# A change to a kernel

A Trainium2 kernel in raw Bass. Each change is traced through the code before it is run; then its result is given, and at the end why.

## The reference

~~~python
import numpy as np
import jax
import jax.numpy as jnp
def _softmax(x, axis=-1):
    return jax.nn.softmax(x, axis=axis)
def _gelu(x):
    return jax.nn.gelu(x, approximate=True)
def _silu(x):
    return jax.nn.silu(x)
def _sigmoid(x):
    return jax.nn.sigmoid(x)
def _layernorm(x, axis=-1, eps=1e-05):
    m = jnp.mean(x, axis=axis, keepdims=True)
    v = jnp.var(x, axis=axis, keepdims=True)
    return (x - m) / jnp.sqrt(v + eps)
def _scatter_add(tgt, idx, src, axis=0):
    return tgt.at[idx].add(src)
def _segment_sum(src, seg, n):
    return jax.ops.segment_sum(src, seg, n)
kernel_name = 'mk_gnn_resnorm_d1_gnn_r8_f0331b'
def setup_inputs(seed: int=0):
    np.random.seed(seed)
    _w = jnp.asarray
    def _rec_inputs():
        import jax
        import jax.numpy as jnp
        _gk = jax.random.key(seed)
        x = -0.0002117 + 1 * jax.random.normal(jax.random.fold_in(_gk, 1), (6250, 512), jnp.float32)
        _s = jax.random.randint(jax.random.fold_in(_gk, 2), (50000,), 0, 6250, jnp.int32)
        _d = jax.random.randint(jax.random.fold_in(_gk, 3), (50000,), 0, 6250, jnp.int32)
        _loop = jnp.arange(6250, dtype=jnp.int32)
        src = jnp.concatenate([_s, _d, _loop])
        dst = jnp.concatenate([_d, _s, _loop])
        _o = jnp.argsort(dst, stable=True)
        src = src[_o]
        dst = dst[_o]
        return (x, src, dst)
    x, src, dst = _rec_inputs()
    def _L0_gnn_setup():
        import jax, jax.numpy as jnp
        import numpy as np
        N, D = (6250, 512)
        E = 50000
        P_POW, M_SCALE, EPS = (2, 2, 1e-10)
        def _layer_norm(x, gamma, beta, eps=1e-05):
            mu = jnp.mean(x, axis=-1, keepdims=True)
            var = jnp.mean(jnp.square(x - mu), axis=-1, keepdims=True)
            return (x - mu) * jax.lax.rsqrt(var + eps) * gamma + beta
        def _former(Q, V):
            Q = jax.nn.relu(_layer_norm(Q, 1.0, 0.0))
            H = jnp.sum(Q, axis=1, keepdims=True) ** P_POW
            m = (jnp.max(H) - jnp.min(H)) * M_SCALE
            H = jnp.pi / (2.0 * m) * H
            cosQ = Q * jnp.cos(H)
            sinQ = Q * jnp.sin(H)
            out = cosQ @ (cosQ.T @ V) + sinQ @ (sinQ.T @ V)
            norm = cosQ @ jnp.sum(cosQ, axis=0)[:, None] + sinQ @ jnp.sum(sinQ, axis=0)[:, None] + EPS
            return out / norm
        def _gcn(x, edge_index, Wg, bg):
            loop = jnp.arange(N, dtype=edge_index.dtype)
            src = jnp.concatenate([edge_index[0], loop])
            dst = jnp.concatenate([edge_index[1], loop])
            deg = jax.ops.segment_sum(jnp.ones_like(src, dtype=x.dtype), dst, num_segments=N)
            dinv = jax.lax.rsqrt(jnp.maximum(deg, 1e-12))
            coef = (dinv[src] * dinv[dst])[:, None]
            xw = x @ Wg
            return jax.ops.segment_sum(xw[src] * coef, dst, num_segments=N) + bg
        key = jax.random.key(seed)
        ks = jax.random.split(key, 10)
        s = 1.0 / np.sqrt(D)
        return {'x': jax.random.normal(ks[0], (N, D), dtype=jnp.float32), 'edge_index': jax.random.randint(ks[1], (2, E), 0, N, dtype=jnp.int64), 'Wq': jax.random.uniform(ks[2], (D, D), jnp.float32, -s, s), 'bq': jax.random.uniform(ks[3], (D,), jnp.float32, -s, s), 'Wv': jax.random.uniform(ks[4], (D, D), jnp.float32, -s, s), 'bv': jax.random.uniform(ks[5], (D,), jnp.float32, -s, s), 'Wg': jax.random.uniform(ks[6], (D, D), jnp.float32, -s, s), 'bg': jax.random.uniform(ks[7], (D,), jnp.float32, -s, s), 'gamma': jnp.ones((D,), jnp.float32), 'beta': jnp.zeros((D,), jnp.float32)}
    _L0_gnn_all = _L0_gnn_setup()
    _L0_gnn_in = {k: v for k, v in _L0_gnn_all.items() if k in ('Wq', 'bq', 'Wv', 'bv', 'Wg', 'bg', 'gamma', 'beta')}
    del _L0_gnn_all
    return {'x': x, 'src': src, 'dst': dst, 'L0_gnn_Wq': _L0_gnn_in['Wq'], 'L0_gnn_bq': _L0_gnn_in['bq'], 'L0_gnn_Wv': _L0_gnn_in['Wv'], 'L0_gnn_bv': _L0_gnn_in['bv'], 'L0_gnn_Wg': _L0_gnn_in['Wg'], 'L0_gnn_bg': _L0_gnn_in['bg'], 'L0_gnn_gamma': _L0_gnn_in['gamma'], 'L0_gnn_beta': _L0_gnn_in['beta']}
def reference(x, src, dst, L0_gnn_Wq, L0_gnn_bq, L0_gnn_Wv, L0_gnn_bv, L0_gnn_Wg, L0_gnn_bg, L0_gnn_gamma, L0_gnn_beta):
    import jax
    import jax.numpy as jnp
    def _L0_gnn_ref(x, edge_index, Wq, bq, Wv, bv, Wg, bg, gamma, beta):
        import jax, jax.numpy as jnp
        import numpy as np
        N, D = (6250, 512)
        E = 50000
        P_POW, M_SCALE, EPS = (2, 2, 1e-10)
        def _layer_norm(x, gamma, beta, eps=1e-05):
            mu = jnp.mean(x, axis=-1, keepdims=True)
            var = jnp.mean(jnp.square(x - mu), axis=-1, keepdims=True)
            return (x - mu) * jax.lax.rsqrt(var + eps) * gamma + beta
        def _former(Q, V):
            Q = jax.nn.relu(_layer_norm(Q, 1.0, 0.0))
            H = jnp.sum(Q, axis=1, keepdims=True) ** P_POW
            m = (jnp.max(H) - jnp.min(H)) * M_SCALE
            H = jnp.pi / (2.0 * m) * H
            cosQ = Q * jnp.cos(H)
            sinQ = Q * jnp.sin(H)
            out = cosQ @ (cosQ.T @ V) + sinQ @ (sinQ.T @ V)
            norm = cosQ @ jnp.sum(cosQ, axis=0)[:, None] + sinQ @ jnp.sum(sinQ, axis=0)[:, None] + EPS
            return out / norm
        def _gcn(x, edge_index, Wg, bg):
            loop = jnp.arange(N, dtype=edge_index.dtype)
            src = jnp.concatenate([edge_index[0], loop])
            dst = jnp.concatenate([edge_index[1], loop])
            deg = jax.ops.segment_sum(jnp.ones_like(src, dtype=x.dtype), dst, num_segments=N)
            dinv = jax.lax.rsqrt(jnp.maximum(deg, 1e-12))
            coef = (dinv[src] * dinv[dst])[:, None]
            xw = x @ Wg
            return jax.ops.segment_sum(xw[src] * coef, dst, num_segments=N) + bg
        Q = jax.nn.relu(x @ Wq + bq)
        V = x @ Wv + bv
        out = _former(Q, V) + _gcn(x, edge_index, Wg, bg) + V
        out = _layer_norm(out, gamma, beta)
        out = jax.nn.relu(out)
        return out
    edge_index = jnp.stack([src, dst])
    x = _layernorm(x + _L0_gnn_ref(x, edge_index, L0_gnn_Wq, L0_gnn_bq, L0_gnn_Wv, L0_gnn_bv, L0_gnn_Wg, L0_gnn_bg, L0_gnn_gamma, L0_gnn_beta), axis=-1)
    return x
_drawn_inputs = setup_inputs
def setup_inputs(seed=0):
    import zlib
    import numpy as np
    out = dict(_drawn_inputs(seed))
    spreads = {'L0_gnn_gamma': (1.0, 0.2), 'L0_gnn_beta': (0.0, 0.1)}
    factors = {}
    for name, (base, spread) in spreads.items():
        noise = np.random.default_rng([zlib.crc32(name.encode()), seed]).standard_normal(out[name].shape)
        drawn = base * np.exp(spread * noise) if base else spread * noise
        out[name] = jnp.asarray(drawn.astype(out[name].dtype))
    for name, factor in factors.items():
        out[name] = (out[name] * factor).astype(out[name].dtype)
    return out
~~~

## The kernel

This version passes the check below. Parts that the changes do not touch are left out, as marked.

~~~python
from contextlib import ExitStack
import numpy as np
import concourse.bass as bass
from concourse import mybir
F32 = mybir.dt.float32
F32R = mybir.dt.float32r
F16 = mybir.dt.float16
BF16 = mybir.dt.bfloat16
I32 = mybir.dt.int32
U32 = mybir.dt.uint32
U16 = mybir.dt.uint16
ALU = mybir.AluOpType
ACT = mybir.ActivationFunctionType
AX = mybir.AxisListType
P = 128
LEAD = 18
# ... lines 17 to 28 left out
def build_layer(nc, x, src, dst, Wq, bq, Wv, bv, Wg, bg, gamma, beta, out):
    N, D = x.shape
    E = src.shape[0]
    B = D // P
    TILES = -(-N // P)
    FULL = N // P
    TAIL = N - FULL * P
    CHUNKS = -(-E // P)
    GROUPS = -(-CHUNKS // P)
    GROUP, STAIRS = 9, 4
    HOTS = GROUP - STAIRS
    HIST_TILES = -(-CHUNKS // (3 * GROUP))
    SCALED = HIST_TILES + 4
    PER_TILE = 18
# ... lines 43 to 49 stand in the diff
    LN_EPS = 1e-5
    NORM_EPS = 1e-10
# ... lines 52 to 54 left out
    STEPS = TILES * PER_TILE
# ... lines 56 to 71 left out
    with ctx:
        def sb(name, shape, dt):
            return ctx.enter_context(nc.sbuf_tensor(name, shape, dt))
# ... lines 75 to 81 left out
        pairs = sb("pairs", [P, PAIRS, PAIR], F32)
        operands = sb("operands", [P, 8, D], F32R)
        stage = sb("stage", [P, 6, D], F32)
        combine = sb("combine", [P, D], F32)
        bias = sb("bias", [P, 2, D], F32)
        extra_row = sb("extra_row", [P, PAIR], F32)
        extra_hot = sb("extra_hot", [P, P], BF16)
        extra_index = sb("extra_index", [P, 1], U32)
        extra_dst = sb("extra_dst", [P, 1], F32)
        src_cols = sb("src_cols", [P, COLS], U16)
        dst_cols = sb("dst_cols", [P, COLS], F32)
        index_slots = sb("index_slots", [P, 2 * PER_TILE], U32)
        one_hot = sb("one_hot", [P, HOT, P], BF16)
# ... lines 95 to 106 stand in the diff
        row_sum = sb("row_sum", [P, TILES], F32)
        schedule = sb("schedule", [1, 3 * TILES], I32)
# ... lines 109 to 114 left out
        small = sb("small", [P, 16], F32)
        first_node = sb("first_node", [P, TILES], F32)
# ... lines 117 to 123 stand in the diff
        part = lambda n, w=COLS: nodes[:, n * COLS:n * COLS + w]
        dst_nat = part(0).bitcast(I32)
        src_nat = part(1).bitcast(I32)
        src_f = part(2)
        dst_i = part(3).bitcast(I32)
        mod_i = part(4).bitcast(I32)
        div_i = part(5).bitcast(I32)
        bias_raw = nodes[:, 12 * D:13 * D]
        neg = nodes[:, 40 * D:40 * D + COLS]
        degrees = nodes[:, 42 * D:42 * D + P]
        late = 44 * D
        dst_f = nodes[:, late:late + COLS]
        dst_mod = nodes[:, late + COLS:late + 2 * COLS]
        misc = nodes[:, late + 2 * COLS:late + 2 * COLS + 600]
        undo = nodes[:, late + 2 * COLS + 600:late + 2 * COLS + 600 + P]
        chunk_id = misc[:, 0:GROUPS]
# ... lines 140 to 145 left out
        stair_edge = combine[:, 0:3 * HIST_TILES * STAIRS]
        dst_div = extra_row[:, :].bitcast(BF16)[:, 0:COLS]
# ... lines 148 to 155 left out
        iota_bf = sb("iota_bf", [P, P], BF16)
        zero_bf = sb("zero_bf", [P, P], BF16)
        UNIT_AT, STAIR_AT = 0, 64
        raws = [nodes[:, (32 + n * B) * D:(32 + (n + 1) * B) * D].rearrange("p (k n) -> p k n", n=D)
                for n in range(3)]
        g_hi, g_lo = (gathered[:, n * B * D:(n + 1) * B * D].rearrange("p (b d) -> p b d", d=D) for n in range(2))
        row_ring = [gathered[:, n * PAIR:(n + 1) * PAIR] for n in range(RING)]
        def halves(row):
            return row[:, 0:D // 2].bitcast(F16), row[:, D // 2:D].bitcast(F16)
        def scale_of(row):
            return row[:, D:D + 1]
        def pairs_until(t):
            return 0 if t < SCALED else min(t - 3, (7 * (t - SCALED + 1)) // 2) if t < TILES else TILES
# ... lines 169 to 180 stand in the diff
            return ap[:, t * w:(t + 1) * w] if isinstance(t, int) else ap[:, bass.ds(t * w, w)]
        def dram_rows(ap, t, r):
# ... lines 183 to 190 left out
        def column(ap, c):
            return ap[:, c:c + 1] if isinstance(c, int) else ap[:, bass.ds(c, 1)]
# ... lines 193 to 201 stand in the diff
            "q_kept", "angle_ready", "cos_sin_ready", "m_summed", "m_hi", "moment_ready",
            "moment_hi", "sums_kept", "sums_turned", "cs_rounded", "o_products", "o_hi", "o_norm_ready", "o_stats1", "o_squared1", "o_squared2",
            "o_final", "o_scaled2", "dve_chain", "edges_f", "ident_ready", "raw_split",
            "edges_turned", "edges_kept", "limits_ready", "limits_turned", "ranges_ready",
            "ranges_turned", "schedule_ready", "dst_staged", "bins_used", "bins_ready", "g_x_split",
# ... lines 207 to 210 left out
            "affine_linked", "o_factors_linked", "g_raw_loaded", "q_raw_loaded", "v_raw_loaded",
# ... lines 212 to 224 left out
        def wait_apart(eng, semaphore, value):
            value = eng.to_reg(value) if not isinstance(value, int) else value
            eng.wait_ge(s["setup_done"], 1)
            eng.wait_ge(semaphore, value)
# ... lines 229 to 255 left out
        def in_flight(begin, tiles, q):
            for t in range(tiles):
                if 0 <= q - begin(t) <= DRAIN:
# ... lines 259 to 275 stand in the diff
                    sp.wait_ge(s["degrees_summed"], 1)
                else:
                    sp.wait_ge(s["g_x_turned"], freed(t, 2 if t < WIDE + 2 else 4))
# ... lines 279 to 287 stand in the diff
            sp.dma_start(bias[:, 0, :], row(bq)).then_inc(s["bias_loaded"], 16)
            sp.dma_start(bias[:, 1, :], row(bv)).then_inc(s["bias_loaded"], 16)
            sp.dma_start(bias_raw, row(bg)).then_inc(s["bias_loaded"], 16)
            def xt_view(t):
                return dram_rows(turned_x, t, P).rearrange("p (l d) -> p l d", d=D)
            def xt_store(t):
                sp.wait_ge(s["g_x_split"], done(t))
                both = plain(operands[:, :, :]).rearrange("p (l n) d -> p l n d", l=2)[:, :, t % 4, :]
                sp.dma_start(xt_view(t), both).then_inc(xt_stored[t % 4], 16)
            def table_store(t):
                sp.wait_ge(s["pair_split"], t + 1)
                sp.dma_start(dram_rows(table, t, P), pairs[:, t % PAIRS, :]).then_inc(pair_stored[t % PAIRS], 16)
            def x_load(t, j):
                sp.wait_ge(s["q_summed"], done(nth(FULL - QV_RING + j)) if t < QV_RING else freed(nth(t), QV_RING))
                both = plain(operands[:, :, :]).rearrange("p (l n) d -> p l n d", l=2)[:, :, 1 + j, :]
                sp.dma_start(both, xt_view(t)).then_inc(x_loaded[j], 16)
# ... lines 304 to 314 left out
            for n in range(4):
                sp.wait_ge(xt_stored[n], 16 * len(range(n, QV_TILES, 4)))
# ... lines 317 to 320 left out
            for n in range(PAIRS):
                sp.wait_ge(pair_stored[n], 16 * len(range(n, TILES, PAIRS)))
            def own_load(seq):
                sp.wait_ge(s["own_added"], freed(seq, 1))
                sp.dma_start(own_rows, dram_rows(table, seq, P)).then_inc(s["own_loaded"], 16)
            def combine_load(seq):
                sp.wait_ge(s["combined_stored"], seq * 16)
                sp.dma_start(combine[:, :], dram_rows(values, seq, P)).then_inc(s["combine_loaded"], 16)
            def v_load(g, t):
                sp.wait_ge(s["m_split"], freed(g, 2))
                sp.dma_start(stage[:, g % 2, :], dram_rows(values, t, P)).then_inc(mv_loaded[g % 2], 16)
            def combined_load(n):
                sp.wait_ge(o_stored[n % 4], n // 4 * 16)
                sp.wait_ge(s["combined_stored"], n * 16 + 16)
                sp.dma_start(stage[:, 2 + n % 4, :], dram_rows(combined, n, P)).then_inc(oc_loaded[n % 4], 16)
            def out_x_load(n, r):
                sp.wait_ge(s["o_stats2"], freed(n, 2))
                sp.dma_start(stage[0:r, n % 2, :], dram_rows(x, n, r)).then_inc(ox_loaded[n % 2], 16)
            for q in range(-HEAD, STEPS):
# ... lines 340 to 342 left out
                if q >= 0 and k == 8:
                    sp.wait_ge(v_stored[v_slot(seq)], 16 * (v_stores_before(seq) + 1))
# ... lines 345 to 348 left out
                if q == ANGLES:
                    for t in (FULL - 1, FULL, QV_TILES - 3, QV_TILES - 2, QV_TILES - 1):
                        sp.wait_ge(v_stored[v_slot(t)], 16 * (v_stores_before(t) + 1))
                    sp.wait_ge(s["v_kept"], done(TILES - 1))
                    sp.wait_ge(s["q_biased"], done(TILES - 1))
                    sp.dma_start(bias[:, 1, :], row(bg)).then_inc(s["rows_bias_loaded"], 16)
                    sp.dma_start(bias[:, 0, :], row(gamma)).then_inc(s["rows_bias_loaded"], 16)
# ... lines 356 to 362 left out
                if q == OUT_AT:
                    sp.wait_ge(s["moment_split"], 8)
                    sp.dma_start(bias[:, 1, :], row(beta)).then_inc(s["rows_bias_loaded"], 16)
# ... lines 366 to 369 left out
                        out_x_load(n, rows_of(n))
            for n in range(4):
# ... lines 372 to 379 stand in the diff
            pool.affine_select(out=ident[:, :], in_=ident[:, :], compare_op=ALU.not_equal, fill=1.0, base=0,
                               pattern=[[-1, P]], channel_multiplier=1).then_inc(s["consts_set"], 1)
            pool.iota(node_id[:, :], pattern=[[1, P]], base=0, channel_multiplier=0,
                      allow_small_or_imprecise_dtypes=True)
            pool.iota(iota_bf[:, :], pattern=[[1, P]], base=0, channel_multiplier=0,
                      allow_small_or_imprecise_dtypes=True)
            pool.iota(chunk_id, pattern=[[P, GROUPS]], base=0, channel_multiplier=1,
                      allow_small_or_imprecise_dtypes=True)
            pool.iota(first_node[:, :], pattern=[[P, TILES]], base=0, channel_multiplier=0,
                      allow_small_or_imprecise_dtypes=True)
# ... lines 390 to 395 stand in the diff
                               pattern=[[-1, P]], channel_multiplier=1).then_inc(s["undo_ready"], 1)
            pool.wait_ge(s["undo_ready"], 2)
            pool.affine_select(out=undo, in_=undo, compare_op=ALU.not_equal, fill=-0.5, base=1,
                               pattern=[[-1, P]], channel_multiplier=1).then_inc(s["undo_ready"], 1)
            pool.wait_ge(s["undo_ready"], 3)
            pool.affine_select(out=undo[:, 0:1], in_=undo[:, 0:1], compare_op=ALU.not_equal, fill=0.5, base=1 - P,
                               pattern=[[-1, 1]], channel_multiplier=1).then_inc(s["undo_ready"], 1)
# ... lines 403 to 407 left out
            def lay_out(seq):
                first = pool.value_load(column(schedule, seq), min_val=0, max_val=CHUNKS - 1)
                surplus = surplus_of(pool, seq)
# ... lines 411 to 416 stand in the diff
                    .then_inc(s["chunk_indexed"], 1)
                return surplus
            def gather_tile(seq, surplus):
                at = seq % 2 * PER_TILE
                pool.wait_ge(s["chunk_indexed"], done(seq))
                following = None
                for k in range(PER_TILE):
# ... lines 424 to 427 left out
                    pool.indirect_dma_start(
                        out=plain(row_ring[k % RING]), out_offset=None, in_=table,
                        in_offset=bass.IndirectOffsetOnAxis(ap=index_slots[:, at + k:at + k + 1], axis=0)
                    ).then_inc(landed[k % RING], 16)
                with pool.If(surplus > 0):
                    first, end = surplus_range(pool, seq)
# ... lines 434 to 440 stand in the diff
                        pool.indirect_dma_start(
                            out=extra_row[:, :], out_offset=None, in_=table,
# ... lines 443 to 450 left out
        def _(act):
            for name in ("g_x_hi", "g_kept", "stairs_ready", "q_rect", "q_root",
                         "q_kept", "m_hi", "o_hi", "o_root1", "o_root2", "o_scaled2"):
                act.sem_inc(s[name], LEAD)
# ... lines 455 to 460 stand in the diff
                x_hi = operands[:, t % 4, :].rearrange("p (b c) -> p b c", c=P)[:, :, 0:r]
# ... lines 462 to 471 left out
            def square(n):
                act.wait_ge(s["g_kept"], done(n))
                act.wait_ge(s["squared"], n)
                act.activation(squares_out, tile_of(nodes, n), ACT.Square, accum_out=column(row_square, n))\
                    .then_inc(s["squared"], 1)
            def pair_hi(n):
                act.wait_ge(s["factors_ready"], factors_for(n))
                act.wait_ge(pair_stored[n % PAIRS], n // PAIRS * 16)
                act.activation(halves(pairs[:, n % PAIRS, :])[0], tile_of(nodes, n), ACT.Copy,
                               scale=column(row_factor, n)).then_inc(s["pair_hi"], 1)
            def stairs(b):
# ... lines 483 to 486 left out
                last.then_inc(s["stairs_ready"], 1)
# ... lines 488 to 498 left out
            def q_normalise(t):
                q, st = q_tile(t), stats[:, nth(t) % 3, :]
                act.wait_ge(s["q_scaled"], done(nth(t)))
                act.activation(q, q, ACT.Relu, scale=st[:, 3:4], bias=st[:, 4:5],
                               accum_out=column(row_sum, t)).then_inc(s["q_kept"], 1)
            def beside_g(u):
                if QV_TILES <= u - 1 < TILES:
                    v_store(u - 1)
                    q_rectify(u - 1)
                if QV_TILES <= u - 2 < TILES:
                    q_root(u - 2)
                if QV_TILES <= u - 3 < TILES:
                    q_normalise(u - 3)
            g_step(0, 0, P)
            g_step(1, 1, P)
            for t in range(0, TILES):
                if t == 0:
                    act.wait_ge(s["columns_ready"], 1)
# ... lines 517 to 527 left out
                if t == 12:
                    act.wait_ge(s["bias_summed"], 1)
# ... lines 530 to 532 left out
                if t == 36:
                    act.wait_ge(s["raw_split"], 1 + 2 * B)
# ... lines 535 to 548 left out
            def store_combined(seq):
                act.wait_ge(s["gcn_combined"], done(seq))
                act.dma_start(dram_rows(combined, seq, P), combine[:, 0:D]).then_inc(s["combined_stored"], 16)
# ... lines 552 to 564 left out
            def o_round(n, slot):
                act.wait_ge(s["o_turned"], done(n))
# ... lines 567 to 623 left out
        def _(dve):
            def linked(name, item, count):
                step = [0]
                def link(ins, apart=False):
                    step[0] += 1
                    ins.then_inc(s[name], 1)
                    if apart:
                        wait_apart(dve, s[name], item * count + step[0])
                    else:
                        dve.wait_ge(s[name], item * count + step[0])
                return link
            link = linked("dve_chain", 0, 0)
            for name in ("g_x_split", "bins_ready", "own_added", "gcn_combined",
                         "v_kept", "q_biased", "q_stats", "q_scaled", "m_split", "o_split", "o_norm_ready",
                         "o_stats1", "o_stats2", "o_final", "chunk_hot"):
# ... lines 639 to 673 stand in the diff
            down = lambda ap: ap.unsqueeze(2).to_broadcast(wide)
            def factors(a, b):
                square, scale, factor = row_square[:, a:b], row_scale[:, a:b], row_factor[:, a:b]
                dve.wait_ge(s["squared"], b)
                link(dve.tensor_tensor(square, square, dinv[:, a:b], ALU.mult))
                link(dve.tensor_tensor(square, square, dinv[:, a:b], ALU.mult))
                link(dve.tensor_scalar(scale.bitcast(I32), square.bitcast(I32), 24, 23,
                                       ALU.arith_shift_right, ALU.arith_shift_left))
                link(dve.tensor_scalar(scale, scale, 2.0 ** 50, 2.0 ** -60, ALU.mult, ALU.max))
                link(dve.reciprocal(factor, scale))
                dve.tensor_tensor(own_scale[:, a:b], scale, dinv[:, a:b], ALU.mult)
                dve.tensor_tensor(factor, factor, dinv[:, a:b], ALU.mult).then_inc(s["factors_ready"], 1)
            def pair_split(n):
                pair = pairs[:, n % PAIRS, :]
                hi, lo = halves(pair)
                dve.wait_ge(s["pair_hi"], n + 1)
# ... lines 690 to 695 stand in the diff
                if 3 <= t < 3 + 4 * B and t % 2:
                    n, b = 1 + (t - 3) // (2 * B), (t - 3) // 2 % B
                    dve.wait_ge(s["raw_rounded"], n + 1)
                    dve.tensor_tensor(weights[:, 2 * n - 1, b, :], raws[n][:, b, :], plain(weights[:, 2 * n - 2, b, :]),
                                      ALU.subtract).then_inc(s["raw_split"], 1)
                if t == HIST_TILES:
                    dve.wait_ge(s["degrees_summed"], 1)
                    dve.tensor_copy(degrees, banks[5][:, 0:P]).then_inc(s["degrees_flat"], 1)
                if t == HIST_TILES + 1:
                    dve.wait_ge(s["degrees_turned"], 1)
                    dve.tensor_scalar(dinv[:, :], banks[6][:, 0:TILES], 1.0, 1e-12, ALU.add, ALU.max)                        .then_inc(s["degrees_kept"], 1)
# ... lines 707 to 747 left out
                if t == 41:
                    link(dve.tensor_tensor(col[0:TILES, 1:2], col[0:TILES, 1:2], col[0:TILES, 2:3], ALU.max))
                    dve.tensor_tensor(col[0:TILES, 3:4], col[0:TILES, 1:2], col[0:TILES, 2:3], ALU.subtract)                        .then_inc(s["ranges_ready"], 1)
# ... lines 751 to 753 left out
                if t == 45:
                    dve.wait_ge(s["schedule_ready"], 1)
                    dve.sem_inc(s["setup_done"], 1)
# ... lines 757 to 766 left out
            def g_split(t, n, r):
# ... lines 768 to 771 left out
                dve.tensor_tensor(x_lo, turned, plain(x_hi), ALU.subtract).then_inc(s["g_x_split"], 1)
            def v_keep(t):
# ... lines 774 to 776 left out
                dve.tensor_tensor(stage[:, 3 + slot, :], banks[2 + t % QV_RING if t < QV_TILES else 5][:, :], bias[:, 1, :],
                                  ALU.add).then_inc(s["v_kept"], 1)
            def q_bias(t):
                dve.wait_ge(s["q_summed"], done(nth(t)))
                dve.tensor_tensor(q_tile(t), banks[5 + t % QV_RING if t < QV_TILES else 0][:, :], bias[:, 0, :],
                                  ALU.add).then_inc(s["q_biased"], 1)
# ... lines 783 to 788 left out
            def q_factors(t):
                st = stats[:, nth(t) % 3, :]
                link = linked("factors_linked", nth(t), 1)
                dve.wait_ge(s["q_root"], done(nth(t)))
# ... lines 793 to 802 stand in the diff
                    q_factors(u - 3)
            g_split(0, 0, P)
            g_split(1, 1, P)
# ... lines 806 to 811 stand in the diff
                    bins(3 * t + 1)
                    bins(3 * t + 2)
                beside_g(t)
                between_tiles(t)
            for n in range(pairs_until(TILES - 2), pairs_until(TILES - 1)):
                pair_split(n)
            for group in FACTOR_GROUPS:
                if group[2] == TILES:
# ... lines 820 to 843 stand in the diff
                dve.wait_ge(s["own_loaded"], seq * 16 + 16)
                link = linked("own_linked", seq, 1)
                hi, lo = halves(own_rows)
                link(dve.scalar_tensor_tensor(combine[:, :], hi, column(own_scale, seq), combine[:, :],
                                              ALU.mult, ALU.add))
                dve.scalar_tensor_tensor(combine[:, :], lo, column(own_scale, seq), combine[:, :],
                                         ALU.mult, ALU.add).then_inc(s["own_added"], 1)
            def extra_chunks(seq, surplus):
                with dve.If(surplus > 0):
                    with dve.Fori(0, surplus):
# ... lines 854 to 860 stand in the diff
                dve.wait_ge(s["own_added"], done(seq))
                dve.wait_ge(s["gcn_summed"], done(seq))
                dve.scalar_tensor_tensor(combine[:, :], gcn_banks[seq % 2][:, :], column(dinv, seq), combine[:, :],
                                         ALU.mult, ALU.add).then_inc(s["gcn_combined"], 1)
# ... lines 865 to 867 left out
            def spread_extremes():
                dve.wait_ge(s["q_kept"], done(TILES - 1))
                link(dve.tensor_tensor(h, row_sum[:, :], row_sum[:, :], ALU.mult))
# ... lines 871 to 873 left out
                dve.tensor_scalar(small[:, 1:2], small[:, 1:2], -1.0, None, ALU.mult).then_inc(s["spread_step"], 1)
            def scale_angles():
# ... lines 876 to 881 left out
                dve.tensor_scalar(small[0:1, 6:7], small[0:1, 5:6], PI, None, ALU.mult).then_inc(s["spread_step"], 1)
            def reduce_angles():
# ... lines 884 to 893 left out
                dve.tensor_scalar(pair[:, :, 0], turns, -1.0, HALF_PI, ALU.mult, ALU.add).then_inc(s["angle_ready"], 1)
            def split_angles():
                dve.wait_ge(s["cs_rounded"], 1)
                dve.tensor_tensor(both_parts[:, :], ident[0:4, 0:2], ident[0:4, 2:4], ALU.add)
                dve.tensor_tensor(cs[:, :, 2:4], pair, plain(cs[:, :, 0:2]), ALU.subtract).then_inc(s["cs_split"], 1)
            def m_split(sweep, t):
# ... lines 900 to 905 left out
                dve.scalar_tensor_tensor(v_lo, stage[:, slot, :], column(cos_sin, t * 2 + sweep),
                                         plain(v_hi), ALU.mult, ALU.subtract).then_inc(s["m_split"], 1)
            def moments(sweep):
# ... lines 909 to 918 left out
                else:
                    dve.wait_ge(s["moment_split"], 4)
                for b in range(B):
                    at = 2 * b + sweep
                    dve.scalar_tensor_tensor(stage[:, 2 + b, :], bias[:, 1, :], moment_sums[:, at:at + 1],
                                             banks[3 + b][:, :], ALU.mult, ALU.add).then_inc(s["moment_ready"], 1)
                for b in range(B):
                    dve.wait_ge(s["moment_hi"], 4 * sweep + b + 1)
                    dve.tensor_tensor(weights[:, 2 * sweep + 1, b, :], stage[:, 2 + b, :],
                                      plain(weights[:, 2 * sweep, b, :]), ALU.subtract)\
                        .then_inc(s["moment_split"], 1)
            def o_split(n, slot):
                dve.wait_ge(s["o_hi"], done(n))
                dve.tensor_tensor(operands[:, 2 * slot + 1, :], turned_banks[slot][:, :],
                                  plain(operands[:, 2 * slot, :]), ALU.subtract).then_inc(s["o_split"], 1)
            def o_norm(n, slot):
# ... lines 935 to 943 left out
                dve.tensor_scalar(st[:, 4:6], pair, st[:, 7:8], None, ALU.mult).then_inc(s["o_norm_ready"], 1)
# ... lines 945 to 1038 left out
        def _(pe):
            for name in ("g_x_turned", "g_summed", "bins_used", "chunk_summed", "gcn_summed",
                         "v_summed", "q_summed", "m_summed", "o_turned", "o_normed", "o_products"):
                pe.sem_inc(s[name], LEAD)
            pe.sem_inc(s["extra_summed"], LEAD)
            extras_done = pe.alloc_register("pe_extras")
            pe.reg_mov(extras_done, 0)
            def products(out_ap, pairs, start, stop):
                for n, ((a_hi, a_lo), (b_hi, b_lo)) in enumerate(pairs):
                    pe.matmul(out_ap, a_hi, b_hi, start=start and n == 0, stop=False, skip_group_check=True)
                    pe.matmul(out_ap, a_hi, b_lo, start=False, stop=False, skip_group_check=True)
                    last = pe.matmul(out_ap, a_lo, b_hi, start=False, stop=stop and n == len(pairs) - 1,
# ... lines 1051 to 1065 stand in the diff
                    pe.matmul(banks[6][:, 0:TILES], ident[:, :], degrees[:, UNIT_AT:UNIT_AT + TILES],
                              start=True, stop=False, skip_group_check=True)
                    pe.matmul(banks[6][:, 0:TILES], undo, degrees[:, STAIR_AT:STAIR_AT + TILES],
                              start=False, stop=True, skip_group_check=True).then_inc(s["degrees_turned"], 1)
                if t == 37:
                    pe.wait_ge(s["limits_ready"], 1)
                    pe.matmul(banks[6][0:TILES, 0:P], lim_lo, ident[:, :], start=True, stop=True)
                    pe.matmul(banks[6][0:TILES, P:2 * P], lim_hi, ident[:, :], start=True, stop=True)\
# ... lines 1074 to 1090 left out
            def bins(b):
                half = b % 2
                pe.wait_ge(s["bins_ready"], done(b))
                pe.wait_ge(s["stairs_ready"], done(b))
# ... lines 1095 to 1107 left out
            def qv_beside_g(t):
                if t == QV_TILES:
                    pe.wait_ge(s["raw_split"], 1 + 2 * B)
# ... lines 1111 to 1116 left out
            def g_tile(t, n, r):
# ... lines 1118 to 1127 left out
                if t < HIST_TILES:
                    bins(3 * t + 1)
                    bins(3 * t + 2)
                if t == HIST_TILES - 1:
                    pe.matmul(banks[5][:, 0:P], zero_bf[:, :], zero_bf[:, :], start=False, stop=True,
                              skip_group_check=True).then_inc(s["degrees_summed"], 1)
                between_tiles(t)
# ... lines 1135 to 1141 stand in the diff
                g_tile(t, t % 2, rows_of(t))
            def chunk(seq, k):
# ... lines 1144 to 1147 left out
                pe.matmul(gcn_banks[seq % 2][:, :], one_hot[:, k % HOT, :], hi, start=k == 0, stop=False,
                          skip_group_check=True)
                pe.matmul(gcn_banks[seq % 2][:, :], one_hot[:, k % HOT, :], lo, start=False, stop=False,
                          skip_group_check=True).then_inc(s["chunk_summed"], 1)
            def end_tile(seq, surplus):
                with pe.If(surplus > 0):
                    with pe.Fori(0, surplus):
                        had = pe.snap(extras_done)
                        pe.wait_ge(s["extra_ready"], had + 1)
# ... lines 1157 to 1236 left out
            def o_turn(n, slot):
                pe.wait_ge(s["o_split"], freed(n, 2))
                pe.wait_ge(s["o_norm_ready"], freed(n, 2))
                turn(turned_banks[slot], q_tile(n), P).then_inc(s["o_turned"], 1)
# ... lines 1241 to 1274 left out
            for q in range(-HEAD, STEPS + DRAIN):
# ... lines 1276 to 1294 left out
                if q == OUT_AT:
                    pe.wait_ge(s["moment_split"], 8)
# ... lines 1297 to 1321 left out
~~~

## The check

Each version is built for the chip and then run in the instruction-level simulator with its race detector on. The run must end, and the outputs must be finite and agree with the reference within bounds. A version can fail by a data race, a semaphore race, a deadlock, NaN or inf, wrong values, a read of memory that it has not written, or a refusal by the build. The simulator fills memory that was never written with NaN and refuses most reads of bytes that still belong to an earlier tile.

## Change 1, to the kernel above

~~~diff
--- before.py
+++ after.py
@@ -43,7 +43,7 @@
     RING = 9
     HOT = 6
     PAIRS = 4
-    EARLY_SQUARES = 16
+    EARLY_SQUARES = 8
     AHEAD = 12
     LAY_OUT = 11
     COLS = GROUPS * P
@@ -95,12 +95,13 @@
         ident = sb("ident", [P, P], F32)
         ident_r = sb("ident_r", [P, P], F32R)
         node_id = sb("node_id", [P, P], F32)
-        tile_nodes = sb("tile_nodes", [P, 2, P], F32)
+        squares_out = sb("squares_out", [P, D], BF16)[:, :]
         row_square = sb("row_square", [P, TILES], F32)
         row_scale = sb("row_scale", [P, TILES], F32)
         row_factor = sb("row_factor", [P, TILES], F32)
         own_scale = sb("own_scale", [P, TILES], F32)
         dst_slots = sb("dst_slots", [P, 2 * PER_TILE], F32)
+        dst_in_tile = sb("dst_in_tile", [P, 2 * PER_TILE], F32)
         zeros_r = sb("zeros_r", [P, P], F32R)
         dinv = sb("dinv", [P, TILES], F32)
         cos_sin = sb("cos_sin", [P, 2 * TILES], F32)
@@ -117,7 +118,7 @@
         ones = sb("ones", [1, P], F32)
         banks = [bank(f"bank{n}") for n in range(8)]
         gcn_banks = banks[0:2]
-        edge_banks = banks[6], banks[7], banks[0], banks[4]
+        edge_banks = banks[6], banks[7], banks[0], banks[6]
         sum_rows = stage[0:4, 2, :]
         turned_banks = banks[2], banks[7]
         ln_eps = small[:, 15:16]
@@ -169,12 +170,11 @@
         def squares_until(t):
             if t < HIST_TILES:
                 return min(t + 1, EARLY_SQUARES)
-            return min(t + 1, EARLY_SQUARES + 2 * (t - HIST_TILES + 1))
-        FACTOR_GROUPS = [(0, 16, SCALED - 1), (16, 22, SCALED), (22, 28, SCALED + 3), (28, 34, SCALED + 6),
+            return min(t + 1, EARLY_SQUARES + 3 * (t - HIST_TILES + 1))
+        FACTOR_GROUPS = [(0, 14, SCALED - 1), (14, 22, SCALED + 1), (22, 28, SCALED + 3), (28, 34, SCALED + 6),
                          (34, 40, SCALED + 9), (40, 45, SCALED + 11), (45, TILES, TILES)]
         def factors_for(n):
             return 1 + sum(n >= b for a, b, t in FACTOR_GROUPS)
-        squares_out = tile_nodes[:, :, :].rearrange("p a n -> p (a n)").bitcast(BF16)
         def plain(ap):
             return ap.bitcast(F32)
         def tile_of(ap, t, w=D):
@@ -193,9 +193,9 @@
         s = {}
         for name in (
             "setup_done", "pads_set", "dst_loaded", "src_loaded", "bias_loaded", "g_x_turned",
-            "pair_hi", "pair_split", "factors_ready", "squared", "tile_ids", "own_added", "own_linked", "own_loaded", "combined_stored",
+            "pair_hi", "pair_split", "factors_ready", "squared", "dst_placed", "own_added", "own_linked", "own_loaded", "combined_stored",
             "combine_loaded", "m_split", "v_kept", "q_biased", "rows_bias_loaded",
-            "moment_split", "o_turned", "consts_set", "columns_ready", "undo_ready", "stairs_ready", "bias_summed", "degrees_flat", "degrees_turned", "chunk_indexed", "extra_indexed",
+            "moment_split", "o_turned", "consts_set", "columns_ready", "undo_ready", "stairs_ready", "bias_summed", "degrees_flat", "degrees_turned", "chunk_indexed", "extra_indexed", "extra_staged",
             "chunk_summed", "extra_landed", "extra_summed", "raw_rounded",
             "g_summed", "g_x_hi", "g_kept", "degrees_kept", "root_taken",
             "gcn_combined", "q_summed", "q_rect", "q_stats", "q_root", "q_scaled",
@@ -259,17 +259,20 @@
                     yield t, q - begin(t)
         @block.sync
         def _(sp):
+            whole, left = (GROUPS - 1) * P, E // P - (GROUPS - 1) * P
+            def edge_views(nat):
+                return nat.rearrange("p (g e) -> p g e", e=P)
+            def full_groups(ap, nat, arrived):
+                sp.dma_start(edge_views(nat)[:, 0:GROUPS - 1, :],
+                             ap[0:whole * P].rearrange("(g p e) -> p g e", p=P, e=P)).then_inc(arrived, 16)
+            def last_group(ap, nat, arrived):
+                sp.dma_start(edge_views(nat)[0:left, GROUPS - 1, :],
+                             ap[whole * P:(whole + left) * P].rearrange("(p e) -> p e", e=P)).then_inc(arrived, 16)
+                sp.dma_start(edge_views(nat)[left:left + 1, GROUPS - 1, 0:E - E // P * P],
+                             ap[E // P * P:E].rearrange("(p e) -> p e", p=1)).then_inc(arrived, 16)
+            full_groups(dst, dst_nat, s["dst_loaded"])
             sp.wait_ge(s["pads_set"], 1)
-            for ap, nat, arrived in ((dst, dst_nat, s["dst_loaded"]), (src, src_nat, s["src_loaded"])):
-                view = nat.rearrange("p (g e) -> p g e", e=P)
-                whole = (GROUPS - 1) * P
-                left = E // P - whole
-                sp.dma_start(view[:, 0:GROUPS - 1, :],
-                             ap[0:whole * P].rearrange("(g p e) -> p g e", p=P, e=P)).then_inc(arrived, 16)
-                sp.dma_start(view[0:left, GROUPS - 1, :],
-                             ap[whole * P:(whole + left) * P].rearrange("(p e) -> p e", e=P)).then_inc(arrived, 16)
-                sp.dma_start(view[left:left + 1, GROUPS - 1, 0:E - E // P * P],
-                             ap[E // P * P:E].rearrange("(p e) -> p e", p=1)).then_inc(arrived, 16)
+            last_group(dst, dst_nat, s["dst_loaded"])
             def g_load(t):
                 r, n = rows_of(t), x_slot(t)
                 if t in (WIDE + 2, WIDE + 3):
@@ -279,9 +282,10 @@
                 sp.dma_start(stage[0:r, n, :], dram_rows(x, t, r)).then_inc(g_x_loaded[n], 16)
             def raw_load(raw, weight, arrived):
                 sp.dma_start(raw, weight.rearrange("(k p) n -> p k n", p=P)).then_inc(s[arrived], 16)
-            raw_load(raws[0], Wg, "g_raw_loaded")
             g_load(0)
             g_load(1)
+            full_groups(src, src_nat, s["src_loaded"])
+            last_group(src, src_nat, s["src_loaded"])
             raw_load(raws[1], Wq, "q_raw_loaded")
             raw_load(raws[2], Wv, "v_raw_loaded")
             row = lambda v: v.rearrange("(a n) -> a n", a=1).to_broadcast([P, D])
@@ -372,8 +376,9 @@
                 sp.wait_ge(o_stored[n], 16 * len(range(n, TILES, 4)))
         @block.gpsimd
         def _(pool):
-            pool.memset(dst_nat, -1)
-            pool.memset(src_nat, 0).then_inc(s["pads_set"], 1)
+            whole = (GROUPS - 1) * P
+            pool.memset(dst_nat[:, whole:COLS], -1)
+            pool.memset(src_nat[:, whole:COLS], 0).then_inc(s["pads_set"], 1)
             pool.memset(nodes[:, FULL * D:], 0.0)
             pool.memset(ident[:, :], 0.0).then_inc(s["consts_set"], 1)
             pool.wait_ge(s["consts_set"], 1)
@@ -390,6 +395,7 @@
             pool.memset(zero_bf[:, :], 0.0).then_inc(s["consts_set"], 1)
             pool.sem_inc(s["chunk_indexed"], LEAD)
             pool.sem_inc(s["extra_indexed"], LEAD)
+            pool.sem_inc(s["extra_staged"], LEAD)
             pool.memset(undo, 0.0).then_inc(s["undo_ready"], 1)
             pool.wait_ge(s["undo_ready"], 1)
             pool.affine_select(out=undo, in_=undo, compare_op=ALU.not_equal, fill=0.5, base=0,
@@ -411,6 +417,7 @@
                 at = seq % 2 * PER_TILE
                 if seq >= 2:
                     pool.wait_ge(s["chunk_hot"], done(chunk_number(seq - 2, PER_TILE - 1)))
+                    pool.wait_ge(s["dst_placed"], seq - 1)
                 pool.tensor_copy(dst_slots[:, at:at + PER_TILE], dst_cols[:, bass.ds(first, PER_TILE)])\
                     .then_inc(s["dst_staged"], 1)
                 pool.tensor_copy(index_slots[:, at:at + PER_TILE], src_cols[:, bass.ds(first, PER_TILE)])\
@@ -434,7 +441,9 @@
                     with pool.Fori(first + PER_TILE, end) as c:
                         had = pool.snap(extras_done)
                         wait_apart(pool, s["extra_summed"], had + LEAD)
-                        pool.tensor_copy(extra_dst[:, :], column(dst_cols, c))
+                        pool.tensor_copy(extra_dst[:, :], column(dst_cols, c)).then_inc(s["extra_staged"], 1)
+                        wait_apart(pool, s["extra_staged"], had + (1 + LEAD))
+                        pool.tensor_scalar(extra_dst[:, :], extra_dst[:, :], float(seq * P), None, ALU.subtract)
                         pool.tensor_copy(extra_index[:, :], column(src_cols, c))\
                             .then_inc(s["extra_indexed"], 1)
                         wait_apart(pool, s["extra_indexed"], had + (1 + LEAD))
@@ -455,6 +464,7 @@
             def round_weight(n, name, hi):
                 act.wait_ge(s[name], 16)
                 act.copy(hi, raws[n]).then_inc(s["raw_rounded"], 1)
+            act.dma_start(raws[0], Wg.rearrange("(k p) n -> p k n", p=P)).then_inc(s["g_raw_loaded"], 16)
             round_weight(0, "g_raw_loaded", g_hi)
             def g_step(t, n, r):
                 turned = banks[1 + n][:, :].rearrange("p (b c) -> p b c", c=P)[:, :, 0:r]
@@ -639,35 +649,32 @@
                 dve.sem_inc(s[name], LEAD)
             extras_done = dve.alloc_register("dve_extras")
             dve.reg_mov(extras_done, 0)
-            dve.wait_ge(s["consts_set"], 3)
-            dve.wait_ge(s["dst_loaded"], 48)
-            dve.wait_ge(s["src_loaded"], 48)
-            dve.tensor_copy(dst_f, dst_nat).then_inc(s["edges_f"], 1)
-            dve.tensor_copy(src_f, src_nat).then_inc(s["edges_f"], 1)
-            dve.tensor_copy(ident_r[:, :], ident[:, :]).then_inc(s["ident_ready"], 1)
             dve.memset(plain(zeros_r[:, :]), 0.0).then_inc(s["ident_ready"], 1)
             dve.memset(ln_eps, LN_EPS)
             dve.memset(ones[:, :], 1.0).then_inc(s["ident_ready"], 1)
-            for n, ap in enumerate((dst_cols, src_cols)):
+            dve.memset(row_sum[:, :], 0.0)
+            dve.wait_ge(s["consts_set"], 3)
+            dve.tensor_copy(ident_r[:, :], ident[:, :]).then_inc(s["ident_ready"], 1)
+            dve.wait_ge(s["dst_loaded"], 48)
+            dve.tensor_copy(dst_f, dst_nat).then_inc(s["edges_f"], 1)
+            dve.wait_ge(s["raw_rounded"], 1)
+            dve.tensor_tensor(g_lo, raws[0], plain(g_hi), ALU.subtract).then_inc(s["raw_split"], 1)
+            def keep_columns(n, ap):
                 dve.wait_ge(s["edges_turned"], 2 * n + 1)
                 dve.tensor_copy(ap[:, 0:B * P], edge_banks[2 * n][:, :]).then_inc(s["edges_kept"], 1)
                 dve.wait_ge(s["edges_turned"], 2 * n + 2)
                 dve.tensor_copy(ap[:, B * P:COLS], edge_banks[2 * n + 1][:, 0:COLS - B * P]).then_inc(s["edges_kept"], 1)
-                if n == 0:
-                    dve.wait_ge(s["edges_kept"], 2)
-                    link(dve.tensor_copy(dst_i, dst_cols[:, :]))
-                    link(dve.tensor_scalar(mod_i, dst_i, P - 1, None, ALU.bitwise_and))
-                    link(dve.tensor_scalar(div_i, dst_i, 7, None, ALU.arith_shift_right))
-                    link(dve.tensor_copy(dst_mod, mod_i))
-                    link(dve.tensor_copy(dst_div, div_i))
-                    link(dve.tensor_scalar(stair_edge.rearrange("p (b c) -> p b c", c=STAIRS),
-                                           dst_mod[:, 0:3 * HIST_TILES * GROUP]
-                                           .rearrange("p (b c) -> p b c", c=GROUP)[:, :, HOTS:GROUP],
-                                           -1.0, 0.5, ALU.mult, ALU.add))
-            dve.wait_ge(s["edges_kept"], 4)
-            dve.memset(row_sum[:, :], 0.0).then_inc(s["columns_ready"], 1)
-            dve.wait_ge(s["raw_rounded"], 1)
-            dve.tensor_tensor(g_lo, raws[0], plain(g_hi), ALU.subtract).then_inc(s["raw_split"], 1)
+            keep_columns(0, dst_cols)
+            dve.wait_ge(s["edges_kept"], 2)
+            link(dve.tensor_copy(dst_i, dst_cols[:, :]))
+            link(dve.tensor_scalar(mod_i, dst_i, P - 1, None, ALU.bitwise_and))
+            link(dve.tensor_scalar(div_i, dst_i, 7, None, ALU.arith_shift_right))
+            link(dve.tensor_copy(dst_mod, mod_i))
+            link(dve.tensor_copy(dst_div, div_i))
+            dve.tensor_scalar(stair_edge.rearrange("p (b c) -> p b c", c=STAIRS),
+                              dst_mod[:, 0:3 * HIST_TILES * GROUP].rearrange("p (b c) -> p b c", c=GROUP)[:, :, HOTS:GROUP],
+                              -1.0, 0.5, ALU.mult, ALU.add).then_inc(s["columns_ready"], 1)
+            dve.wait_ge(s["columns_ready"], 1)
             nat = dst_f.rearrange("p (g e) -> p g e", e=P)
             wide = [P, TILES, GROUPS]
             across = lambda ap: ap.unsqueeze(1).to_broadcast(wide)
@@ -690,6 +697,11 @@
                 dve.scalar_tensor_tensor(lo, tile_of(nodes, n), column(row_factor, n), hi, ALU.mult, ALU.subtract)
                 dve.tensor_copy(scale_of(pair), column(row_scale, n)).then_inc(s["pair_split"], 1)
             def between_tiles(t):
+                if t == 6:
+                    dve.wait_ge(s["src_loaded"], 48)
+                    dve.tensor_copy(src_f, src_nat).then_inc(s["edges_f"], 1)
+                if t == 8:
+                    keep_columns(1, src_cols)
                 if t == 1:
                     dve.wait_ge(s["bias_loaded"], 48)
                     dve.tensor_tensor(bias[:, 1, :], bias[:, 1, :], bias_raw, ALU.add).then_inc(s["bias_summed"], 1)
@@ -793,10 +805,11 @@
                 link(dve.reciprocal(st[:, 3:4], st[:, 2:3]))
                 dve.scalar_tensor_tensor(st[:, 4:5], st[:, 0:1], -1.0, st[:, 3:4],
                                          ALU.mult, ALU.mult).then_inc(s["q_scaled"], 1)
-            def beside_g(u):
+            def keep_beside_g(u):
                 if QV_TILES <= u - 1 < TILES:
                     v_keep(u - 1)
                     q_bias(u - 1)
+            def beside_g(u):
                 if QV_TILES <= u - 2 < TILES:
                     q_variance(u - 2)
                 if QV_TILES <= u - 3 < TILES:
@@ -806,6 +819,7 @@
             for t in range(0, TILES):
                 if t < HIST_TILES:
                     bins(3 * t)
+                keep_beside_g(t)
                 if t + 2 < TILES:
                     g_split(t + 2, t % 2, rows_of(t + 2))
                 if t < HIST_TILES:
@@ -820,24 +834,27 @@
                     factors(*group[0:2])
             for n in range(pairs_until(TILES - 1), TILES):
                 pair_split(n)
+            keep_beside_g(TILES)
             for u in (TILES, TILES + 1, TILES + 2):
                 beside_g(u)
-            def number_nodes(seq):
-                dve.tensor_scalar(tile_nodes[:, seq % 2, :], node_id[:, :], float(seq * P), None, ALU.add)\
-                    .then_inc(s["tile_ids"], 1)
-            number_nodes(0)
+            def place_in_tile(seq):
+                at = seq % 2 * PER_TILE
+                dve.wait_ge(s["dst_staged"], seq + 1)
+                dve.tensor_scalar(dst_in_tile[:, at:at + PER_TILE], dst_slots[:, at:at + PER_TILE], float(seq * P), None,
+                                  ALU.subtract).then_inc(s["dst_placed"], 1)
             def chunk(seq, k):
                 n = chunk_number(seq, k)
                 row = plain(row_ring[k % RING])
                 if k == 0:
-                    dve.wait_ge(s["dst_staged"], seq + 1)
-                    dve.wait_ge(s["tile_ids"], seq + 1)
+                    if seq == 0:
+                        place_in_tile(0)
+                    dve.wait_ge(s["dst_placed"], seq + 1)
                 if k == PER_TILE - 1 and seq + 1 < TILES:
-                    number_nodes(seq + 1)
+                    place_in_tile(seq + 1)
                 dve.wait_ge(landed[k % RING], seq * (16 * PER_TILE // RING) + 16 * (k // RING + 1))
                 dve.wait_ge(s["chunk_summed"], freed(n, HOT))
-                dve.tensor_scalar(one_hot[:, k % HOT, :], tile_nodes[:, seq % 2, :],
-                                  column(dst_slots, seq % 2 * PER_TILE + k), scale_of(row), ALU.is_equal, ALU.mult)\
+                dve.tensor_scalar(one_hot[:, k % HOT, :], iota_bf[:, :],
+                                  column(dst_in_tile, seq % 2 * PER_TILE + k), scale_of(row), ALU.is_equal, ALU.mult)\
                     .then_inc(s["chunk_hot"], 1)
             def add_own(seq):
                 dve.wait_ge(s["combine_loaded"], seq * 16 + 16)
@@ -854,7 +871,7 @@
                         had = dve.snap(extras_done)
                         dve.wait_ge(s["extra_summed"], had + LEAD)
                         dve.wait_ge(s["extra_landed"], had * 16 + 16)
-                        dve.tensor_scalar(extra_hot[:, :], tile_nodes[:, seq % 2, :], extra_dst[:, 0:1],
+                        dve.tensor_scalar(extra_hot[:, :], iota_bf[:, :], extra_dst[:, 0:1],
                                           scale_of(extra_row), ALU.is_equal, ALU.mult).then_inc(s["extra_ready"], 1)
                         dve.reg_add(extras_done, extras_done, 1)
             def combine_tile(seq):
@@ -1051,15 +1068,19 @@
                                      skip_group_check=True)
                 return last
             pe.wait_ge(s["consts_set"], 3)
-            pe.wait_ge(s["edges_f"], 2)
-            for n, source in enumerate((dst_f, src_f)):
+            pe.wait_ge(s["edges_f"], 1)
+            def turn_edges(n, source):
                 for g in range(GROUPS):
                     last = pe.transpose(edge_banks[2 * n + g // B][:, g % B * P:(g % B + 1) * P],
                                         source[:, g * P:(g + 1) * P], ident[:, :])
                     if g in (B - 1, GROUPS - 1):
                         last.then_inc(s["edges_turned"], 1)
+            turn_edges(0, dst_f)
             pe.wait_ge(s["ident_ready"], 3)
             def between_tiles(t):
+                if t == 7:
+                    pe.wait_ge(s["edges_f"], 2)
+                    turn_edges(1, src_f)
                 if t == HIST_TILES + 1:
                     pe.wait_ge(s["degrees_flat"], 1)
                     pe.wait_ge(s["undo_ready"], 4)
@@ -1135,7 +1156,7 @@
             g_turn(0)
             g_turn(1)
             pe.wait_ge(s["raw_split"], 1)
-            pe.wait_ge(s["edges_kept"], 4)
+            pe.wait_ge(s["edges_kept"], 2)
             pe.matmul(banks[5][:, 0:P], zero_bf[:, :], zero_bf[:, :], start=True, stop=False,
                       skip_group_check=True)
             for t in range(0, TILES):
~~~

### Trace

1. Hunks, in order.
- EARLY_SQUARES 16→8.
- `tile_nodes` goes. `squares_out` becomes its own [P, D] BF16 tensor and `dst_in_tile` [P, 36] F32 is new.
- `edge_banks[3]` moves from banks[4] to banks[6].
- `squares_until` and FACTOR_GROUPS change, and the `squares_out` alias is removed.
- Semaphores: `tile_ids` out; `dst_placed` and `extra_staged` in.
- SP: the dst full groups load before the `pads_set` wait, src loads after g_load(0) and g_load(1), and the Wg load is removed.
- Pool: memsets cover only the last group. `extra_staged` gets LEAD. lay_out waits on `dst_placed`. The extras subtract seq*P.
- ACT issues the Wg load.
- DVE prologue: only dst is converted, turned and kept, then `columns_ready`. src is converted at t == 6 and kept at t == 8.
- DVE: `keep_beside_g` is split out, `place_in_tile` replaces `number_nodes`, and the one-hots compare with `iota_bf`.
- PE: dst is turned before the loop and src at t == 7. The pre-loop wait drops to `edges_kept` 2.

2. Sizes. E = 106250, so CHUNKS = 831, GROUPS = 7, COLS = 896. TILES = 49, FULL = 48, B = 4, HIST_TILES = 31, SCALED = 35. Space: 2 × 128 × 4 = 1024 B leave; 1024 + 144 B arrive. Growth is 144 B per partition.

3. Squares and factors. squares_until(34) = 8 + 12 = 20, and the group due at 34 needs 14. squares_until(36) = 26, against 22. pairs_until(35) = 3. At t = 38, 14 pairs are due, and pair 13 lies in the first group; factors_for(14) = 2 asks for the second, due at 36. These counts agree.

4. Pads. Does the early dst DMA collide with the memset? The DMA writes groups 0..5, columns 0..767; the memset covers 768..895. `last_group` follows `sp.wait_ge(s["pads_set"], 1)`, as do both src parts. Each array still raises its semaphore by 3 × 16 = 48. Disjoint and ordered.

5. Wg load. `raws[0]` is nodes columns 32·512 to 36·512. The Pool memset of nodes starts at 48·512. `round_weight` waits `g_raw_loaded` 16, and the ACT queue may issue a DMA. DVE's `raws[0]` read waits `raw_rounded`, which follows it.

6. Constants. `ident_ready` still receives three increments (zeros_r, ones, ident_r), and PE waits for 3. The ident_r copy sits after `consts_set` 3. `iota_bf` is written by Pool before its third `consts_set` increment, on which DVE waits.

7. Banks. Src turn: groups 0..3 go to banks[0], groups 4..6 to banks[6]. Bank 6 held dst groups 0..3, and PE waits `edges_kept` 2 before the loop, so those are copied out. The printed use of bank 6 for degrees is at t = 32. `edges_turned` reaches 3 and 4, as keep_columns(1) requires. Part of PE's `between_tiles` is left out, so nothing is claimed about bank 0 there.

8. Can t = 6, 7, 8 deadlock? DVE at 6 needs `src_loaded` 48, from SP DMAs that need only `pads_set` and whatever g_load(0) and g_load(1) wait on. PE at 7 needs `edges_f` 2 from DVE at 6. DVE at 8 needs PE at 7. The printed chain is acyclic.

9. Where do the src bytes live between load and t = 8? `part(n)` is nodes[:, 896n : 896n + 896]:
- `src_nat = part(1)`: columns 896..1791.
- `src_f = part(2)`: columns 1792..2687.
G tile n, per `tile_of(nodes, n)`, is columns 512n..512n + 511. So src_nat overlays tiles 1 (512..1023), 2 and 3 (1536..2047); src_f overlays tiles 3, 4 and 5. No hunk moves either name.

10. Who writes these tiles, and when? `square(n)` waits `g_kept` done(n), then reads `tile_of(nodes, n)`. ACT produces `g_kept` (it is in ACT's LEAD list), and pair_hi reads the same tile. The exact writing line is left out, but these readers fix the address. squares_until(t) = min(t+1, 8) asks for tiles 0..6 to be squared by about t = 6, so they must be stored by then.

11. What held those stores back before? ACT at t == 0 has `act.wait_ge(s["columns_ready"], 1)`. The old `columns_ready` came after DVE waited `edges_kept` 4, hence after both src_nat and src_f were dead. The new one is on the stair_edge tensor_scalar, after `edges_kept` 2 and the dst links only. Its chain holds `dst_loaded` 48 and no `src_loaded`.

12. Could another wait order them? `src_loaded` is now waited only in `if t == 6` on DVE. g_load(0) and g_load(1) precede src on the SP queue, but the Trainium skill's page on DMA states that completion is not FIFO per issuing engine and nothing orders DMAs across the 16 engines; besides, an earlier load completing says nothing about a later src load. ACT needs x tiles, dst and Wg for tile 1. None of these is a wait on `src_loaded`.

13. First trips. Tile 1's result goes to columns 512..1023, while the src full_groups DMA writes 896..1663, the last group up to 1791. Columns 896..1023 have two writers, ACT and the DMA. Tiles 2 and 3 repeat this overlap.

14. Even if the DMA always lands early, ACT replaces the indices in tiles 1..3 with G values before DVE converts at t = 6. Its copy to src_f then overwrites part of G tile 3, all of 4 and part of 5, which pair_hi needs near t = 35. The indices would be junk, and the indirect gathers could leave the table. Those effects come after the overlapping writes.

15. dst work areas: dst_i, mod_i and div_i (columns 2688..5375) are consumed before `columns_ready`. dst_f and dst_mod sit at 44·512 on. No trouble there.

16. place_in_tile. lay_out(seq) waits dst_placed seq−1, which is the placement of seq−2, last reader of that half of dst_slots. `dst_placed` seq+1 is waited before chunk 0 reads dst_in_tile. For tile 1 at k = 17 of tile 0, dst_staged 2 is needed; the layout step is at LAY_OUT = 11, although its call is in left-out lines. Padding −1 − 128·seq never equals 0..127, which bf16 holds exactly.

17. Extras. extra_dst is staged, waited, then shifted in place on Pool partition-wise. The DVE read follows `extra_landed`, and the refill waits `extra_summed`. Operands are SBUF F32, legal on Pool.

18. Ranking. The overlay of src_nat and src_f with early G tiles is met first, on every schedule, as accesses that no semaphore orders. Corrupted indices follow it. The forecast is a data race between the src load into nodes and ACT's G-tile writes, with bad gathers or wrong values as the lesser alternative.

Verdict before the run: it fails with a data race (chance of passing: 5 in 100).

### Result

The version produced NaN or inf.

~~~text
NonfiniteError: pairs has 32768 nonfinite elements, 50%
~~~

## Trying a fix

Step 14 found it, with step 9's addresses: `src_f` starts at column 1792, so it covers the last 256 of tile 3's 512 columns. That gives 128 × 256 = 32768 overflowing fp16 elements in `pairs`, the message's 50%. Both views need columns whose G tiles come after t = 8.

~~~diff
--- before.py
+++ after.py
@@ -125,6 +125,6 @@
         part = lambda n, w=COLS: nodes[:, n * COLS:n * COLS + w]
         dst_nat = part(0).bitcast(I32)
-        src_nat = part(1).bitcast(I32)
-        src_f = part(2)
+        src_nat = part(16).bitcast(I32)
+        src_f = part(17)
         dst_i = part(3).bitcast(I32)
         mod_i = part(4).bitcast(I32)
~~~

The views now take columns 14336 to 16127, tiles 28 to 31, below `raws` at 16384 and clear of `bias_raw`. PE turns `src_f` at t = 7, after `edges_f` 2, so G writes there likely follow through `g_summed`. No space is added. Remaining risks are an unseen early view in left-out lines, or a race that the NaN failure hid; both look small, since bank 6, the counts and the placement steps agree. Chance of passing: 85 in 100.

The patched version passed the check.

The run confirms that moving both views clears the NaN or inf, and no other complaint appears; the patched version was not run on a chip. It cures the fault: src stays clear of early G tiles through its turn at t = 7. It gives up neither the late src work nor space. The step from `g_summed` to the G store is a guess at left-out lines, and the message names only `pairs`, not tile 3; its count fits that tile, since `src_f` covers 256 columns of tile 3, all 512 of tile 4 and 128 of tile 5.

## Why change 1 failed

The rule comes from the code: an overlay on `nodes` is safe only until a G tile in its columns is stored. ACT's t == 0 wait protected these views while `columns_ready` meant that src was finished.

The overflow follows from `factors`: `row_factor` is about 2^14 over the row norm, and float bits read as integers near 1e9 exceed F16. That needs a norm taken before the overwrite; `squares_until(3)` = 4 fits this, though its caller is left out. On a chip, G rows would be destroyed too, and source indices wherever the G store follows the src load.

The trace in hindsight. Steps 9 to 14 reached the overlay, but step 18 ranked it wrongly: "accesses that no semaphore orders" on "every schedule". The message reports no race. Step 13's pair, the src DMA against ACT's G store, has no ordering in the printed lines, yet the run's first complaint was the nonfinite value; whether the checker saw that pair as a race is not shown.

Step 14 had the deciding event but closed on junk indices and bad gathers. It did not ask whether the overwritten G data stays finite in F16, and `pair_hi` comes before any gather from `table`. The exponent shift and the `2.0 ** 50` in `factors` fit a sound row to the range of F16, so values near 1e9 under a norm taken earlier overflow. The patched version does not have step 13's overlap with early tiles.

To carry over. When the last use of a view of a larger array is moved later, list which tiles own those columns, when each is stored, and which wait held that store back. Then carry the overwritten values through the next narrowing write, here F16 with a scale of about 2^14 over the row norm, to see whether they stay finite.
